# A change to a kernel

A Trainium2 kernel in raw Bass. Each change is traced through the code before it is run; then its result is given, and at the end why.

## The inputs

The reference program's inputs, by name, type and shape:

~~~text
x: float32 [3125, 256]
src: int32 [50000]
dst: int32 [50000]
edge_weight: float32 [50000]
L0_gnn_eps: float32 []
L0_gnn_W1: float32 [256, 512]
L0_gnn_b1: float32 [512]
L0_gnn_g1: float32 [512]
L0_gnn_beta1: float32 [512]
L0_gnn_W2: float32 [512, 1024]
L0_gnn_b2: float32 [1024]
L0_gnn_g2: float32 [1024]
L0_gnn_beta2: float32 [1024]
L0_gnn_W3: float32 [1024, 512]
L0_gnn_b3: float32 [512]
L0_gnn_g3: float32 [512]
L0_gnn_beta3: float32 [512]
L0_gnn_W4: float32 [512, 256]
L0_gnn_b4: float32 [256]
L0_ffn_router_w1: float32 [256, 128]
L0_ffn_router_b1: float32 [128]
L0_ffn_router_w2: float32 [128, 6]
L0_ffn_router_b2: float32 [6]
L0_ffn_expert_w1: float32 [6, 256, 256]
L0_ffn_expert_b1: float32 [6, 256]
L0_ffn_expert_w2: float32 [6, 256, 256]
L0_ffn_expert_b2: float32 [6, 256]
L0_ffn_expert_w3: float32 [6, 256, 256]
L0_ffn_expert_b3: float32 [6, 256]
L1_gnn_kernel: float32 [256, 256]
L1_gnn_bias: float32 [256]
L1_ffn_attention_mask: float32 [8, 1, 1, 128]
L1_ffn_wr: float32 [256, 1]
L1_ffn_br: float32 [1]
L1_ffn_w1: float32 [256, 1024]
L1_ffn_b1: float32 [1024]
L1_ffn_w2: float32 [1024, 256]
L1_ffn_b2: float32 [256]
L2_gnn_W1l: float32 [512, 256]
L2_gnn_b1: float32 [512]
L2_gnn_W1r: float32 [512, 256]
L2_gnn_W2l: float32 [256, 512]
L2_gnn_b2: float32 [256]
L2_gnn_W2r: float32 [256, 512]
L2_ffn_W_gat: float32 [256, 16]
L2_ffn_att_src: float32 [4, 4]
L2_ffn_att_dst: float32 [4, 4]
L2_ffn_b_gat: float32 [16]
L2_ffn_ln_gamma: float32 [16]
L2_ffn_ln_beta: float32 [16]
L2_ffn_W1: float32 [4, 256, 512]
L2_ffn_b1: float32 [4, 512]
L2_ffn_W2: float32 [4, 512, 256]
L2_ffn_b2: float32 [4, 256]
L2_ffn_edge_index: int32 [2, 32768]
L3_gnn_W: float32 [256, 256]
L3_gnn_b: float32 [256]
L3_ffn_gate_w: float32 [256, 16]
L3_ffn_gate_b: float32 [16]
L3_ffn_w1: float32 [16, 256, 512]
L3_ffn_b1: float32 [16, 512]
L3_ffn_w2: float32 [16, 512, 256]
L3_ffn_b2: float32 [16, 256]
L3_ffn_gamma: float32 [256]
L3_ffn_beta: float32 [256]
~~~

## The kernel

This version passes the check below. Parts that the changes do not touch are left out, as marked.

~~~python
from contextlib import ExitStack
import numpy as np
import concourse.bass as bass
import concourse.mybir as mybir
F32 = mybir.dt.float32
I32 = mybir.dt.int32
U32 = mybir.dt.uint32
ALU = mybir.AluOpType
ACT = mybir.ActivationFunctionType
AX = mybir.AxisListType
N = 3125
P = 125
NT = N // P
# ... lines 14 to 46 left out
class Steps:
    def __init__(self, eng, sem):
        self.eng, self.sem, self.n, self.turn = eng, sem, 0, 0
    def done(self, ins):
        ins.then_inc(self.sem, 1)
        self.n += 1
    def then(self, ins):
        self.done(ins)
        self.eng.wait_ge(self.sem, self.turn + self.n)
# ... lines 56 to 58 left out
    def lag(self, ins, behind):
        self.done(ins)
        self.eng.wait_ge(self.sem, self.turn + self.n - behind)
    def all(self):
        self.eng.wait_ge(self.sem, self.turn + self.n)
    def enter(self, i, each):
        self.first, self.each, self.turn = self.n, each, i * each
    def leave(self, turns):
        assert self.n == self.first + self.each, (self.n - self.first, self.each)
        self.n, self.turn = self.first + self.each * turns, 0
# ... lines 69 to 102 left out
    def take(self, *shape, rows=LANES, dtype=None):
        words = int(np.prod(shape))
        assert self.at + words <= self.end, (self.at, words, self.end)
        v = self.t[0:rows, self.at:self.at + words]
        self.at += words
        if dtype is not None:
            v = v.bitcast(dtype)
        if len(shape) == 2:
            v = v.rearrange("p (a b) -> p a b", a=shape[0])
        elif len(shape) == 3:
            v = v.rearrange("p (a b c) -> p a b c", a=shape[0], b=shape[1])
        return v
def over(ap, n):
    return ap.unsqueeze(2).to_broadcast([ap.shape[0], ap.shape[1], n])
def across(ap, n):
    return ap.unsqueeze(1).to_broadcast([ap.shape[0], n, ap.shape[1]])
def constants(nc, ctx, arena):
# ... lines 120 to 122 left out
    c = {
        "ident": sb("ident", [LANES, LANES]),
        "ones": sb("ones", [LANES, LANES]),
        "before": early.take(LANES),
        "after": sb("after", [LANES, LANES]),
        "zeros": arena[:, YT_AT:YT_AT + ZEROS],
        "lane": sb("lane", [LANES, LANES]),
# ... lines 130 to 134 left out
    with Phase(nc, "const") as ph:
        s = ph.sem("set")
        block = ph.block()
        @block.gpsimd
        def _(pool):
            st = Steps(pool, s)
            pool.memset(c["ident"], 0.0).then_inc(s, 1)
            pool.memset(c["ones"], 1.0).then_inc(s, 1)
            pool.memset(c["before"], 0.0).then_inc(s, 1)
            pool.iota(c["lane_i"], pattern=[[1, LANES]], base=0, channel_multiplier=0).then_inc(s, 1)
            pool.iota(c["tile_i"], pattern=[[1, T_MAIN]], base=0, channel_multiplier=0).then_inc(s, 1)
            st.n = 5
            pool.wait_ge(s, 5)
            st.done(pool.affine_select(out=c["ident"], in_=c["ident"], compare_op=ALU.not_equal, fill=1.0,
                                       base=0, pattern=[[-1, LANES]], channel_multiplier=1))
            st.done(pool.affine_select(out=c["before"], in_=c["before"], compare_op=ALU.is_ge, fill=1.0,
                                       base=0, pattern=[[-1, LANES]], channel_multiplier=1))
            st.done(pool.affine_select(out=c["after"], in_=c["ones"], compare_op=ALU.is_ge, fill=0.0,
                                       base=-1, pattern=[[-1, LANES]], channel_multiplier=1))
            pool.wait_ge(s, 8)
        @block.vector
        def _(dve):
            dve.wait_ge(s, 5)
            dve.tensor_copy(c["lane"], c["lane_i"])
            dve.tensor_copy(c["tile"], c["tile_i"])
            dve.memset(c["zeros"], 0.0)
    return c
class Scatter:
    def __init__(self, c, a, parts, n_each, table):
        self.dma, self.table, self.parts, self.n_each = c["pool_dma"], table, parts, n_each
        self.turns, self.at = n_each // STEP, 0
        assert self.turns * STEP == n_each
        self.place(a)
    def place(self, a):
        self.rec = a.take(self.n_each, 4, rows=self.parts)
        self.slot = a.take(self.n_each, rows=self.parts, dtype=I32)
        self.rec_ring = a.take(2, GROUP, 4, rows=self.parts)
        self.slot_ring = a.take(2, GROUP, rows=self.parts, dtype=I32)
    def run(self, ph, pool, turns=None):
        turns = self.turns - self.at if turns is None else turns
        copied = ph.sem("ring_copied")
        counts = ph.sem("ring_turns")
        def turn(i, at, first=False):
            for h in range(2):
                if not first:
                    self.dma.wait(pool, h, at * GROUP)
                of = (at * 2 + h) * GROUP
                pool.tensor_copy(self.rec_ring[:, h, :, :], self.rec[:, bass.ds(of, GROUP), :])
                pool.tensor_copy(self.slot_ring[:, h, :], self.slot[:, bass.ds(of, GROUP)]).then_inc(copied, 1)
                pool.wait_ge(copied, i * 2 + (h + 1))
                pool.sem_inc(counts, 1)
                for j in range(GROUP):
                    pool.indirect_dma_start(
                        self.table,
                        bass.IndirectOffsetOnAxis(ap=self.slot_ring[:, h, j:j + 1].bitcast(U32), axis=0),
                        self.rec_ring[:, h, j, :], None).then_inc(self.dma.sems[h], 16)
        first = 0
        if self.at == 0:
            turn(0, 0, first=True)
            first = 1
        if turns > first:
            with pool.Fori(first, turns) as i:
                turn(i, i + self.at)
        self.at += turns
        if self.at == self.turns:
            for h in range(2):
                self.dma.wait(pool, h, self.turns * GROUP)
                self.dma.finished(h, self.turns * GROUP)
def beside_work(ph, block, job):
    if job is not None:
        @block.gpsimd
        def _(pool):
            job[0].run(ph, pool, job[1])
def bucket_sort(nc, name, c, arena, key, other, weight, parts, tiles, place_scale, scatter, places, spill=None, beside=None,
                clear=None):
    n_each = key.shape[0] // parts
    table, rec, slot_i = scatter.table, scatter.rec, scatter.slot
    a = Arena(arena, X_AT, EARLY_AT)
    key_i = a.take(n_each, rows=parts, dtype=I32)
    oth_i = a.take(n_each, rows=parts, dtype=I32)
    wgt = a.take(n_each, rows=parts)
    key_f = a.take(n_each, rows=parts)
    bucket = a.take(n_each, rows=parts)
    slot_f = a.take(n_each, rows=parts)
    shared = a.take(NT * max(n_each, tiles))
    hot = shared[0:parts, 0:NT * n_each].rearrange("p (b i) -> p b i", b=NT)
    run = a.take(2, n_each, rows=parts)
    pads = a.take(tiles, 4)
    total = a.take(NT, rows=parts)
    count = a.take(NT)
    tiles_of = a.take(NT)
    upto = a.take(NT)
    first = a.take(NT)
    cmp = shared[0:1, 0:NT * tiles].rearrange("p (t b) -> p t b", b=NT)
    place_f = a.take(tiles, rows=1)
    with Phase(nc, name) as ph:
        loaded = ph.sem("edges_loaded")
        step = ph.sem("dve_step")
        counted = ph.sem("counted")
        padded = ph.sem("pads_set")
        table_clear = ph.sem("table_clear")
        slots_ready = ph.sem("slots_ready")
        cleared = ph.sem("clear_done")
        spilled = ph.sem("spilled")
        ps = ph.psum("sums", [LANES, 2, 512])
        block = ph.block()
        @block.sync
        def _(sp):
            view = lambda v: v.rearrange("(p i) -> p i", p=parts)
            sp.dma_start(key_i, view(key)).then_inc(loaded, 16)
            sp.dma_start(oth_i, view(other)).then_inc(loaded, 16)
            if weight is not None:
                sp.dma_start(wgt, view(weight)).then_inc(loaded, 16)
            sp.wait_ge(padded, 1)
            sp.dma_start(table.rearrange("(p t) c -> p (t c)", p=LANES),
                         pads.rearrange("p t c -> p (t c)")).then_inc(table_clear, 16)
            sp.wait_ge(table_clear, 16)
            if clear is not None:
                words = clear.shape[0] * D // LANES
                view = clear.rearrange("(p r) d -> p (r d)", p=LANES)
                for at in range(0, words, ZEROS):
                    sp.dma_start(view[:, at:at + ZEROS], c["zeros"]).then_inc(cleared, 16)
                sp.wait_ge(cleared, 16 * (words // ZEROS))
        @block.vector
        def _(dve):
            st = Steps(dve, step)
            dve.memset(pads, 0.0).then_inc(step, 1)
            st.n = 1
            dve.wait_ge(step, 1)
            dve.memset(pads[:, :, 1], -1.0).then_inc(padded, 1)
            dve.wait_ge(loaded, 32 if weight is None else 48)
            st.then(dve.tensor_copy(key_f, key_i))
            st.then(dve.tensor_scalar(bucket, key_f, -float(P // 2), 1.0 / P, ALU.add, ALU.mult))
            st.then(dve.tensor_scalar_add(bucket, bucket, ROUND))
            st.then(dve.tensor_scalar_add(bucket, bucket, -ROUND))
            st.done(dve.tensor_copy(rec[:, :, 0].bitcast(I32), oth_i))
            st.done(dve.tensor_copy(rec[:, :, 3].bitcast(I32), key_i))
            if weight is None:
                st.done(dve.memset(rec[:, :, 2], 0.0))
# ... lines 274 to 284 stand in the diff
            st.then(dve.tensor_scalar_add(tiles_of, tiles_of, ROUND))
            st.then(dve.tensor_scalar_add(tiles_of, tiles_of, -ROUND))
            st.then(dve.tensor_tensor_scan(upto, c["ones"][:, 0:NT], tiles_of, 0.0, ALU.mult, ALU.add))
# ... lines 288 to 301 stand in the diff
            st.then(dve.tensor_reduce(place_f, cmp, AX.X, ALU.add))
            st.then(dve.tensor_scalar(places, place_f, float(NT - 1), float(place_scale), ALU.min, ALU.mult))
        @block.tensor
        def _(pe):
            pe.wait_ge(step, 1 + 8 + NT)
            pe.matmul(ps[:, 0, 0:NT], c["ones"][0:parts, :], total, start=True, stop=True)
            pe.matmul(ps[:, 1, 0:NT], c["before"][0:parts, :], total, start=True, stop=True).then_inc(counted, 1)
        beside_work(ph, block, beside)
        if spill is None:
            return
        @block.scalar
        def _(act):
            act.wait_ge(slots_ready, 1)
            for to, of in zip(spill, (flat(rec), slot_i)):
                act.dma_start(to, of).then_inc(spilled, 16)
            act.wait_ge(spilled, 32)
def degrees(nc, name, c, a, scatter, degree, beside):
    parts, n_each = scatter.parts, scatter.n_each
    bf16 = mybir.dt.bfloat16
    key = a.take(n_each, rows=parts)
    bucket = a.take(n_each, rows=parts)
    by_target = a.take(2, GROUP * P // 2, rows=parts).bitcast(bf16).rearrange("p h (g c) -> p h g c", g=GROUP)
    by_bucket = a.take(2, GROUP * 13, rows=parts).bitcast(bf16).rearrange("p h (g c) -> p h g c", g=GROUP)
    with Phase(nc, name) as ph:
        step, ready, used = (ph.sem(x) for x in ("dve_step", "group_ready", "group_used"))
        ps = ph.psum("deg", [LANES, 512])
        block = ph.block()
        beside_work(ph, block, beside)
        @block.vector
        def _(dve):
            st = Steps(dve, step)
            st.then(dve.tensor_copy(key, scatter.rec[:, :, 3].bitcast(I32)))
            st.then(dve.tensor_tensor(bucket, key, scatter.rec[:, :, 1], ALU.subtract))
            st.then(dve.tensor_scalar_mul(bucket, bucket, 1.0 / P))
            st.then(dve.tensor_scalar_add(bucket, bucket, ROUND))
            st.then(dve.tensor_scalar_add(bucket, bucket, -ROUND))
            with dve.Fori(0, scatter.turns) as i:
                for h in range(2):
                    dve.wait_ge(used, i * 2 + (h + 1))
                    at = (i * 2 + h) * GROUP
                    dve.tensor_tensor(by_target[:, h, :, :], over(scatter.rec[:, bass.ds(at, GROUP), 1], P),
                                      across(c["lane"][0:parts, 0:P], GROUP), ALU.is_equal)
                    dve.tensor_tensor(by_bucket[:, h, :, 0:NT], over(bucket[:, bass.ds(at, GROUP)], NT),
                                      across(c["lane"][0:parts, 0:NT], GROUP), ALU.is_equal).then_inc(ready, 1)
            dve.wait_ge(used, 2 * scatter.turns + 2)
            st.then(dve.tensor_copy(degree, ps[0:P, 0:NT]))
        @block.tensor
        def _(pe):
            pe.sem_inc(used, 2)
            def turn(i, first=False, final=False):
                for h in range(2):
                    pe.wait_ge(ready, i * 2 + (h + 1))
                    for j in range(GROUP):
                        last = pe.matmul(ps[0:P, 0:NT], by_target[:, h, j, :], by_bucket[:, h, j, 0:NT],
                                         start=(first and h == 0 and j == 0), stop=(final and h == 1 and j == GROUP - 1))
                    last.then_inc(used, 1)
            turn(0, first=True)
            with pe.Fori(1, scatter.turns - 1) as i:
                turn(i)
            turn(scatter.turns - 1, final=True)
def records(view, table):
    return view, table.rearrange("(t p) c -> p t c", p=LANES)
def load(nc, name, loads):
    with Phase(nc, name) as ph:
        s = ph.sem("loaded")
        block = ph.block()
        @block.sync
        def _(sp):
            for to, of in loads:
                sp.dma_start(to, of).then_inc(s, 16)
            sp.wait_ge(s, 16 * len(loads))
def graph_sum(nc, name, c, arena, rows, rec, places, acc, tiles, weighted, bias=None, arrived=(), table=None):
    a = Arena(arena, TMP_AT, REC_AT)
    msg = a.take(RING, GROUP, D)
    hot = a.take(RING, GROUP, P)
    own = a.take(RING, GROUP, 4)
    bodies = tiles // (RING * GROUP)
    with Phase(nc, name) as ph:
        turns = ph.sem("pool_turns")
        idx_ready = [ph.sem(f"idx_ready{h}") for h in range(RING)]
# ... lines 382 to 385 left out
        step = ph.sem("dve_step")
# ... lines 387 to 391 left out
        def _(sp):
            if bias is not None:
                sp.dma_start(bias[0], bias[1].unsqueeze(0).to_broadcast([P, D])).then_inc(bias_loaded, 16)
# ... lines 395 to 403 left out
        def _(act):
            with act.Fori(0, bodies) as i:
                if table is not None:
                    act.wait_ge(loaded, i * 16 + 16)
                for h in range(RING):
                    act.wait_ge(summed, i * QUADS + (2 * h + 2))
                    act.copy(own[:, h, :, :], rec[:, bass.ds((i * RING + h) * GROUP, GROUP), :])\
                       .then_inc(idx_ready[h], 1)
        @block.gpsimd
        def _(pool):
            with pool.Fori(0, bodies) as i:
# ... lines 415 to 423 left out
        def _(pe):
            pe.sem_inc(summed, QUADS)
            with pe.Fori(0, bodies) as i:
                for h in range(RING):
                    pe.wait_ge(hot_ready[h], i + 1)
                    gathered.wait(pe, h, i * GROUP + GROUP)
                    for q in range(2):
                        pe.wait_ge(freed, i * QUADS + (2 * h + q + 1))
                        for j in range(4):
                            t = 4 * q + j
                            last = pe.matmul(ps[0:P, q, j, :], hot[:, h, t, :], msg[:, h, t, :],
# ... lines 435 to 439 left out
        def _(dve):
# ... lines 441 to 447 left out
            def one_hot(i, h):
                dve.wait_ge(summed, i * QUADS + (2 * h + 2))
                dve.wait_ge(idx_ready[h], i + 1)
                if weighted:
                    for j in range(GROUP):
                        hit = dve.tensor_scalar(hot[:, h, j, :], c["lane"][:, 0:P], own[:, h, j, 1:2], own[:, h, j, 2:3],
                                                ALU.is_equal, ALU.mult)
                else:
                    hit = dve.tensor_tensor(hot[:, h, :, :], over(own[:, h, :, 1], P), across(c["lane"][:, 0:P], GROUP),
                                            ALU.is_equal)
                hit.then_inc(hot_ready[h], 1)
            def add_group(i, h):
                _, place = nc.values_load_multi_w_load_instructions(
                    places[0:1, bass.ds((i * RING + h) * GROUP, GROUP)], engines=(mybir.EngineType.DVE,),
                    min_val=0, max_val=(NT - 1) * D)
                for q in range(2):
                    dve.wait_ge(summed, i * QUADS + (QUADS + 2 * h + q + 1))
                    for j in range(4):
                        to = acc[:, bass.ds(place[4 * q + j], D)]
# ... lines 467 to 470 left out
            with dve.Fori(0, bodies - 1) as i:
                st.enter(i, RING * GROUP)
# ... lines 473 to 475 left out
            st.leave(bodies - 1)
# ... lines 477 to 483 left out
def to_features(nc, name, c, arena, y, yt, prepare, table=None, loads=(), roots=None, beside=None, later=(), arrived=(),
                combine=None, product=None):
    with Phase(nc, name) as ph:
        loaded = ph.sem("loaded")
        step = ph.sem("dve_step")
# ... lines 489 to 502 left out
        def _(sp):
            for to, of in loads:
                sp.dma_start(to, of).then_inc(loaded, 16)
            if product is not None:
                w, w_dram, bias, out, out_table = product
                sp.dma_start(w, w_dram.rearrange("(k p) f -> p k f", p=LANES)).then_inc(weights, 16)
                if bias is not None:
                    sp.dma_start(bias[0], bias[1].unsqueeze(0).to_broadcast([P, D])).then_inc(weights, 16)
# ... lines 511 to 536 left out
            def take(first, n):
                for t in range(first, first + n):
                    dve.wait_ge(multiplied, t + 1)
                    of = ps[0:P, 4 + t % 4, 0:D]
                    if bias is None:
                        dve.tensor_copy(out[:, t, :], of).then_inc(taken, 1)
                    else:
                        dve.tensor_tensor(out[:, t, :], bias[0], of, ALU.add).then_inc(taken, 1)
# ... lines 545 to 601 left out
def row_statistics(dve, st, x, stats, mean, root, spare, tiles=range(NT), before=None):
    for t in tiles:
        if before is not None:
            before(t)
        st.done(dve.bn_stats(stats[:, t, :], x[:, t, :]))
    st.all()
# ... lines 608 to 617 left out
def layer_norm(nc, name, c, arena, x, y, yt, table=None, loads=(), beside=None, plus=None, later=(), arrived=(),
               combine=None, a=None, product=None):
# ... lines 620 to 622 left out
    def prepare(dve, st, quad_ready, asked, rooted, take=None):
# ... lines 624 to 645 left out
        for q, (first, n) in enumerate(quads()):
# ... lines 647 to 656 left out
    to_features(nc, name, c, arena, y, yt, prepare, table, loads, roots=root, beside=beside,
                later=later, arrived=arrived, combine=combine, product=product)
def dense(nc, name, products, bias, out, func, stats=None, beside=None):
    m = out.shape[1]
    with Phase(nc, name) as ph:
# ... lines 662 to 674 left out
        def _(pe):
            pe.wait_ge(loaded, 16 * len(products) + 16)
            def chunk(n, at, cols):
                for fo in range(m):
                    pe.wait_ge(free, n * m + (fo + 1))
                    parts = [(rhs, w, k) for rhs, w, _ in products for k in range(w.shape[1])]
                    for i, (rhs, w, k) in enumerate(parts):
                        last = pe.matmul(ps[:, fo, 0:cols], w[:, k, fo * LANES:(fo + 1) * LANES],
                                         rhs[:, k, bass.ds(at, cols)], start=(i == 0), stop=(i == len(parts) - 1))
                    last.then_inc(multiplied, 1)
            with pe.Fori(0, FULL) as n:
# ... lines 686 to 688 left out
        def _(act):
# ... lines 690 to 693 left out
            def chunk(n, at, cols):
                for fo in range(m):
                    act.wait_ge(multiplied, n * m + (fo + 1))
                    act.activation(out[:, fo, bass.ds(at, cols)], ps[:, fo, 0:cols], func,
                                   bias=bias[0][:, fo:fo + 1]).then_inc(free, 1)
            with act.Fori(0, FULL) as n:
# ... lines 700 to 702 left out
        def _(dve):
            if stats is None:
                return
            def chunk(n, at, cols):
                for fo in range(m):
                    dve.wait_ge(free, n * m + (m + fo + 1))
                    dve.bn_stats(stats[:, fo, bass.ds(n * 6, 6)], out[:, fo, bass.ds(at, cols)])
            with dve.Fori(0, FULL) as n:
                chunk(n, n * CHUNK, CHUNK)
            chunk(FULL, FULL * CHUNK, N - FULL * CHUNK)
def batch_norm_elu(nc, name, a, h, stats, gamma, beta, beside=None, later=()):
# ... lines 714 to 717 left out
    with Phase(nc, name) as ph:
        loaded = ph.sem("loaded")
        step = ph.sem("dve_step")
# ... lines 721 to 736 left out
        def _(dve):
            st = Steps(dve, step)
            for f in range(m):
                st.done(dve.bn_aggr(mv[:, f, :], stats[:, f, :]))
# ... lines 741 to 765 left out
def project(nc, name, ht, w, w_dram, out, bias=None, add=False, table=None, arrives={}, later=()):
    with Phase(nc, name) as ph:
# ... lines 768 to 770 left out
        step = ph.sem("dve_step")
# ... lines 772 to 777 left out
        def _(sp):
            sp.dma_start(w, w_dram.rearrange("(k p) f -> p k f", p=LANES)).then_inc(loaded, 16)
            if bias is not None:
                sp.dma_start(bias[0], bias[1].unsqueeze(0).to_broadcast([P, D])).then_inc(loaded, 16)
# ... lines 782 to 816 left out
def experts(nc, name, c, a, yt, target, hidden, last_w, gates, bias_gates, last_b, count, func, beside=None):
# ... lines 818 to 840 left out
    with Phase(nc, name) as ph:
# ... lines 842 to 850 left out
        step = ph.sem("dve_step")
# ... lines 852 to 863 left out
        def _(sp):
            sp.dma_start(lb_sb, last_b).then_inc(small_loaded, 16)
            with sp.Fori(0, turns) as i:
                for h in range(2):
                    e = i * 2 + h
                    sp.wait_ge(multiplied[-1], i * per_turn + (h + 1) * len(pairs))
                    for j, (w, b) in enumerate(hidden):
                        sp.dma_start(w_sb[j][:, h, :, :],
                                     w[bass.ds(e, 1), :, :].rearrange("e (k p) f -> p (e k) f", p=LANES))\
                            .then_inc(loaded[h], 16)
                        with nc.allow_non_contiguous_dma(reason="a column of biases"):
                            sp.dma_start(b_sb[j][:, h, :], b[bass.ds(e, 1), :].rearrange("e (m p) -> p (e m)", p=LANES))\
                                .then_inc(loaded[h], 16)
                    sp.dma_start(wl_sb[:, h, :, :],
                                 last_w[bass.ds(e, 1), :, :].rearrange("e (k p) f -> p (e k) f", p=LANES))\
                        .then_inc(loaded[h], 16)
        @block.tensor
        def _(pe):
# ... lines 882 to 898 left out
            with pe.Fori(0, turns) as i:
# ... lines 900 to 932 left out
        def _(act):
# ... lines 934 to 938 left out
            with act.Fori(0, turns) as i:
# ... lines 940 to 951 left out
        def _(dve):
            st = Steps(dve, step)
            for t in range(NT):
                dve.wait_ge(b_m, t + 1)
                st.done(dve.tensor_tensor(target[:, t, :], target[:, t, :], ps_o[0:P, t % OUT_BANKS, 0, :], ALU.add))
            dve.wait_ge(step, NT)
            dve.sem_inc(added, per_turn)
            with dve.Fori(0, turns) as i:
                dve.wait_ge(added, i * per_turn + per_turn)
                for h in range(2):
                    dve.tensor_copy(gate[:, h, :], gates[:, :, bass.ds(i * 2 + h, 1)].rearrange("p t e -> p (t e)"))\
# ... lines 963 to 973 left out
PAIR_TILE = 256
# ... lines 975 to 979 left out
def send_to_experts(nc, name, c, a, y, one, two, slots, expert_of, table):
# ... lines 981 to 983 left out
    run = a.take(NT, e, rows=P)
    total = a.take(e, rows=P)
    tiles_of, upto, first = a.take(e), a.take(e), a.take(e)
# ... lines 987 to 991 left out
    before = a.take(LANES)
    with Phase(nc, name) as ph:
        step, counted, ready, set_ = (ph.sem(x) for x in ("dve_step", "counted", "slots_ready", "constants_set"))
# ... lines 995 to 999 left out
        def _(dve):
# ... lines 1001 to 1003 left out
            tt_total = dve.tensor_reduce(total, both.rearrange("p t e -> p e t"), AX.X, ALU.add)
# ... lines 1005 to 1009 left out
            st.then(dve.tensor_tensor_scan(upto, c["ones"][:, 0:e], tiles_of, 0.0, ALU.mult, ALU.add))
# ... lines 1011 to 1013 left out
            for x in range(e):
                st.done(dve.tensor_tensor_scan(run[:, :, x], c["ones"][0:P, 0:NT], both[:, :, x], first[0:P, x:x + 1],
                                               ALU.mult, ALU.add))
            st.all()
            for i, pick in enumerate((one, two)):
                st.then(tt(both, pick, run, ALU.mult))
# ... lines 1020 to 1028 left out
        def _(pe):
            pe.wait_ge(totals, 1)
            pe.wait_ge(set_, 4)
            pe.matmul(ps[:, 0, 0:e], c["ones"][0:P, :], total, start=True, stop=True)
            pe.matmul(ps[:, 1, 0:e], before[0:P, :], total, start=True, stop=True).then_inc(counted, 1)
# ... lines 1034 to 1048 left out
def run_experts(nc, name, c, a, table, expert_of, hidden, last, out_table, func):
# ... lines 1050 to 1065 left out
    with Phase(nc, name) as ph:
        weights = [[ph.sem(f"weights{s}_loaded{h}") for h in range(2)] for s in layers]
        last_weights = [ph.sem(f"last_weights_loaded{h}") for h in range(2)]
        rows = [ph.sem(f"rows_loaded{h}") for h in range(2)]
# ... lines 1070 to 1083 left out
        def _(sp):
            def load_rows(t, h):
                sp.dma_start(xs[h], rows_in[bass.ds(t, 1)].rearrange("t p s d -> p (t s) d")).then_inc(rows[h], 16)
            def load_tile(t, h, more=True):
                ex = sp.value_load(expert_of[0:1, bass.ds(t, 1)], min_val=0, max_val=e - 1)
                for s in layers:
# ... lines 1090 to 1092 left out
                    sp.dma_start(w_sb[s][h], w[bass.ds(ex, 1), :, :].rearrange("e (k p) f -> p (e k) f", p=LANES))\
                      .then_inc(weights[s][h], 16)
                    with nc.allow_non_contiguous_dma(reason="a column of biases"):
                        sp.dma_start(b_sb[s][h], b[bass.ds(ex, 1), :].rearrange("e (m p) -> p (e m)", p=LANES))\
# ... lines 1097 to 1102 left out
                sp.dma_start(wl_sb[h], last[0][bass.ds(ex, 1), :, :].rearrange("e (k p) f -> p (e k) f", p=LANES))\
                  .then_inc(last_weights[h], 16)
                sp.dma_start(bl_sb[h], last[1][bass.ds(ex, 1), :].to_broadcast([LANES, D]))\
                  .then_inc(last_weights[h], 16)
            load_rows(0, 0)
            with sp.Fori(0, turns - 1) as i:
# ... lines 1109 to 1113 left out
        def _(pe):
            def turn(t, h):
                pe.wait_ge(rows[h], (t - h) * 8 + 16)
                for s in range(2):
                    for k in range(DK):
                        done = pe.transpose(ps_t[:, k, s * LANES:(s + 1) * LANES], xs[h][:, s, k * LANES:(k + 1) * LANES],
                                            c["ident"])
                done.then_inc(turned, 1)
            def layer(s, t, h):
# ... lines 1123 to 1129 left out
                for m in range(units):
                    pe.wait_ge(hidden_written[s], t * units + (units + m + 1))
                    for k in range(ins[s]):
                        done = pe.matmul(ps_h[s][:, m, 0:PAIR_TILE], w_sb[s][h][:, k, m * LANES:(m + 1) * LANES],
                                         of[:, k, :], start=(k == 0), stop=(k == ins[s] - 1))
                    done.then_inc(multiplied[s], 1)
            def output(t, h):
# ... lines 1137 to 1139 left out
                for s in range(2):
                    for m in range(units):
                        done = pe.matmul(ps_o[:, h, s, :], hid[-1][h][:, m, s * LANES:(s + 1) * LANES], wl_sb[h][:, m, :],
                                         start=(m == 0), stop=(m == units - 1))
                done.then_inc(last_done, 1)
# ... lines 1145 to 1159 left out
            with pe.Fori(1, turns - 1) as i:
# ... lines 1161 to 1166 left out
        def _(act):
# ... lines 1168 to 1185 left out
            with act.Fori(0, turns - 1) as i:
# ... lines 1187 to 1191 left out
        def _(dve):
            dve.sem_inc(written, 2)
            with dve.Fori(0, turns) as i:
# ... lines 1195 to 1201 left out
        def _(pool):
            pool.sem_inc(counts, 2)
            def store(t, h):
                pool.wait_ge(written, t + 3)
                pool.dma_start(rows_out[bass.ds(t, 1)].rearrange("t p s d -> p (t s) d"), res[h])\
# ... lines 1207 to 1209 left out
            with pool.Fori(1, turns) as i:
# ... lines 1211 to 1221 left out
        self.rows = a.take(RING, 2, D, rows=P)
# ... lines 1223 to 1245 left out
def last_norm(nc, name, a, combine, x, y, gamma, beta, out):
# ... lines 1247 to 1249 left out
    with Phase(nc, name) as ph:
        loaded, step, asked, rooted, ready, stored = (
            ph.sem(s) for s in ("loaded", "dve_step", "root_asked", "root_ready", "quad_ready", "stored"))
# ... lines 1253 to 1255 left out
        def _(dve):
# ... lines 1257 to 1259 left out
            def normalize(q, first, n):
# ... lines 1261 to 1263 left out
                for t in range(first, first + n):
                    st.done(dve.tensor_scalar(y[:, t, :], y[:, t, :], mean[:, t:t + 1], root[:, t:t + 1],
                                              ALU.subtract, ALU.mult))
                st.all()
# ... lines 1268 to 1281 left out
        def _(sp):
            sp.dma_start(g, gamma.unsqueeze(0).to_broadcast([P, D])).then_inc(loaded, 16)
            sp.dma_start(b, beta.unsqueeze(0).to_broadcast([P, D])).then_inc(loaded, 16)
# ... lines 1285 to 1290 left out
def best_two(dve, st, c, scores, gates, tmp, asked, answered):
    e = scores.shape[2]
    rank, one, two, rest, m1, m2, exp, total = tmp
    pick = dve.tensor_tensor
    st.then(dve.tensor_scalar(rank, c["lane"][0:P, 0:e], -1.0, float(e), ALU.mult, ALU.add))
    def best(of, out, value):
        st.then(dve.tensor_reduce(value, of, AX.X, ALU.max))
        st.then(pick(out, of, over(value, e), ALU.is_equal))
        st.then(pick(out, out, across(rank, NT), ALU.mult))
        st.then(dve.tensor_reduce(total, out, AX.X, ALU.max))
        st.then(pick(out, out, over(total, e), ALU.is_equal))
# ... lines 1302 to 1306 left out
    st.then(dve.tensor_scalar_add(total, exp, 1.0))
    st.then(dve.reciprocal(total, total))
    st.then(pick(exp, exp, total, ALU.mult))
    if gates is not None:
        st.then(pick(one, one, over(total, e), ALU.mult))
# ... lines 1312 to 1314 left out
    return (a.take(e, rows=P), a.take(NT, e, rows=P), a.take(NT, e, rows=P), a.take(NT, e, rows=P),
            a.take(NT, rows=P), a.take(NT, rows=P), a.take(NT, rows=P), a.take(NT, rows=P))
def router(nc, name, c, a, src_t, w_dram, b_dram, scores, gates=None, softmax=False, picks=None):
# ... lines 1318 to 1321 left out
    top, total = a.take(NT, rows=P), a.take(NT, rows=P)
    tmp = picks or (best_two_places(a, e) if gates is not None else None)
    with Phase(nc, name) as ph:
        loaded = ph.sem("loaded")
        multiplied = ph.sem("multiplied")
        step = ph.sem("dve_step")
# ... lines 1328 to 1335 left out
        def _(sp):
            with nc.allow_non_contiguous_dma(reason="few scores: short rows"):
                sp.dma_start(w, w_dram.rearrange("(k p) e -> p k e", p=LANES)).then_inc(loaded, 16)
            sp.dma_start(b, b_dram.unsqueeze(0).to_broadcast([P, e])).then_inc(loaded, 16)
# ... lines 1340 to 1348 left out
        def _(dve):
# ... lines 1350 to 1353 left out
            if softmax:
# ... lines 1355 to 1357 left out
                st.then(dve.tensor_reduce(total, scores, AX.X, ALU.add))
                st.then(dve.reciprocal(total, total))
                st.then(dve.tensor_tensor(scores, scores, over(total, e), ALU.mult))
# ... lines 1361 to 1370 left out
def choose_half(nc, name, c, a, scores, gate, chosen, beside=None):
    each = a.take(NT, P, rows=P)
    row = a.take(N, rows=P)
# ... lines 1374 to 1376 left out
    with Phase(nc, name) as ph:
# ... lines 1378 to 1380 left out
        step = ph.sem("dve_step")
        ps = ph.psum("row", [LANES, len(quads()), 512])
# ... lines 1383 to 1385 left out
        def _(pe):
            pe.wait_ge(repeated, 1)
            for q, (t, n) in enumerate(quads()):
                for j in range(n):
                    last = pe.transpose(ps[0:P, q, j * P:(j + 1) * P], each[:, t + j, :], c["ident"][0:P, 0:P])
                last.then_inc(turned, 1)
        @block.scalar
        def _(act):
            for q, (t, n) in enumerate(quads()):
                act.wait_ge(turned, q + 1)
                act.copy(row[:, t * P:(t + n) * P], ps[0:P, q, 0:n * P]).then_inc(copied, 1)
        @block.vector
        def _(dve):
            st = Steps(dve, step)
            dve.tensor_copy(each, over(scores, P)).then_inc(repeated, 1)
            st.then(dve.memset(part, 0.0))
            dve.wait_ge(copied, len(quads()))
            for t in range(NT):
                own, lo, hi = scores[:, t:t + 1], t * P, (t + 1) * P
                if t > 0:
                    st.then(dve.tensor_scalar(spare[:, 0:lo], row[:, 0:lo], own, None, ALU.is_ge, ALU.add,
                                              accum_out=part[:, 0, t:t + 1]))
                st.then(dve.tensor_scalar(spare[:, lo:N], row[:, lo:N], own, None, ALU.is_gt, ALU.add,
                                          accum_out=part[:, 1, t:t + 1]))
                st.then(dve.scalar_tensor_tensor(spare[:, lo:hi], row[:, lo:hi], own, c["after"][0:P, 0:P],
                                                 ALU.is_equal, ALU.mult, accum_out=part[:, 2, t:t + 1]))
# ... lines 1412 to 1424 left out
def attention_scores(nc, name, c, arena, src_t, rec, places, w, picks, src_table):
# ... lines 1426 to 1446 left out
    hot = b.take(RING, GROUP, P)
    head = lambda v: v.rearrange("p t (h g) -> p t h g", h=HEADS)
    def node_terms():
        with Phase(nc, name + "_terms") as ph:
# ... lines 1451 to 1456 left out
            def _(sp):
                sp.dma_start(w_sb, w["W_gat"].rearrange("(k p) e -> p k e", p=LANES)).then_inc(loaded, 16)
                for i, n in enumerate(("att_src", "att_dst")):
                    sp.dma_start(att[:, i, :], w[n].rearrange("h g -> (h g)").unsqueeze(0)
                                 .to_broadcast([P, HEADS * GE])).then_inc(loaded, 16)
# ... lines 1462 to 1485 left out
    def maxima():
        z = Arena(arena, masked_at, YT_AT)
        quad = GROUP // 2
        miss = hot
# ... lines 1490 to 1494 left out
        with Phase(nc, name + "_max") as ph:
# ... lines 1496 to 1498 left out
            kept = ph.sem("groups_kept")
# ... lines 1500 to 1508 left out
            def _(pool):
                with pool.Fori(0, bodies) as i:
# ... lines 1511 to 1519 left out
            def _(act):
                def index(g, h):
                    act.copy(idx[:, h, :], rec[:, bass.ds(g * GROUP, GROUP), 0].bitcast(I32))\
# ... lines 1523 to 1526 left out
                def group(i, h, more):
                    g = i * RING + h
                    gathered.wait(act, h, i * GROUP + GROUP)
                    act.copy(edge[:, bass.ds(g * GROUP, GROUP), :], ring[:, h, :, 0:ROW]).then_inc(kept, 1)
# ... lines 1531 to 1540 left out
                    act.wait_ge(kept, g + 1)
# ... lines 1542 to 1545 left out
                with act.Fori(0, bodies - 1) as i:
# ... lines 1547 to 1551 left out
            def _(dve):
                st = Steps(dve, step)
                def mark(i, h):
                    dve.wait_ge(act_masked, i * units + (2 * h + 2))
                    of = rec[:, bass.ds((i * RING + h) * GROUP, GROUP), 1]
                    dve.tensor_tensor(miss[:, h, :, :], over(of, P), across(c["lane"][:, 0:P], GROUP),
# ... lines 1558 to 1569 left out
                def reduce(i, h, q):
                    u = 2 * h + q
                    dve.wait_ge(turned, i * units + (units + u + 1))
                    st.done(dve.tensor_reduce(new[:, q, :, :], ps[0:P, q, :, :].rearrange("p g (x e) -> p g x e", x=HEADS),
                                              AX.X, ALU.max))
                    _, place = nc.values_load_multi_w_load_instructions(
                        places[0:1, bass.ds((i * RING + h) * GROUP + quad * q, quad)],
                        engines=(mybir.EngineType.DVE,), min_val=0, max_val=(NT - 1) * STRIDE)
                    st.all()
                    dve.sem_inc(reduced, 1)
                    for j in range(quad):
                        to = flat(bests[:, j % ACCS, :, :])[:, bass.ds(place[j], HEADS)]
# ... lines 1582 to 1600 left out
                with dve.Fori(0, bodies - 1) as i:
                    st.enter(i, units * (1 + quad))
                    turn(i, True)
                st.leave(bodies - 1)
                turn(bodies - 1, False)
            @block.tensor
            def _(pe):
                pe.sem_inc(turned, units)
                with pe.Fori(0, bodies) as i:
# ... lines 1610 to 1620 left out
    def target_terms():
        rest = Arena(arena, a.at, YT_AT).take(NT, DST_ROW, rows=P)
        with Phase(nc, name + "_targets") as ph:
# ... lines 1624 to 1626 left out
            def _(dve):
                st = Steps(dve, step)
                tt = dve.tensor_tensor
                for x in range(1, ACCS):
                    st.then(tt(best[:, :, 0:HEADS], best[:, :, 0:HEADS], bests[:, x, :, 0:HEADS], ALU.max))
                    st.done(dve.memset(flat(all_sums[:, x, :, :]), 0.0))
# ... lines 1633 to 1641 left out
                st.done(dve.tensor_copy(ident_b, c["ident"]))
# ... lines 1643 to 1655 left out
    def target_rows():
# ... lines 1657 to 1659 left out
        hot_b = bf16(hot.rearrange("p a b c -> p (a b c)")[:, 0:RING * GROUP * P // 2], (RING, GROUP))
        bodies = T_GAT // (RING * GROUP)
        with Phase(nc, name + "_rows") as ph:
# ... lines 1663 to 1671 left out
            def _(dve):
                def one_hot(i, h):
                    dve.wait_ge(turned, i * RING + (h + 1))
                    dve.tensor_tensor(hot_b[:, h, :, :], over(rec[:, bass.ds((i * RING + h) * GROUP, GROUP), 1], P),
                                      across(c["lane"][:, 0:P], GROUP), ALU.is_equal).then_inc(hot_ready, 1)
                def take(i, h):
                    g = i * RING + h
                    dve.wait_ge(multiplied, g + 1)
                    dve.tensor_reduce(edge_dst[:, bass.ds(g * GROUP, GROUP), :],
                                      ps[:, h % 2, 0:GROUP * STRIDE].rearrange("p (g x w) -> p g w x", g=GROUP, x=PARTS),
                                      AX.X, ALU.add).then_inc(taken, 1)
# ... lines 1683 to 1685 left out
                with dve.Fori(0, bodies - 1) as i:
# ... lines 1687 to 1692 left out
            def _(act):
                with act.Fori(0, bodies) as i:
# ... lines 1695 to 1699 left out
            def _(pe):
# ... lines 1701 to 1706 left out
                def multiply(g, h):
                    _, place = nc.values_load_multi_w_load_instructions(
                        places[0:1, bass.ds(g * GROUP, GROUP)], engines=(mybir.EngineType.PE,),
# ... lines 1710 to 1712 left out
                    for j in range(GROUP):
                        last = pe.matmul(ps[:, h % 2, j * STRIDE:(j + 1) * STRIDE], hot_t[:, h % 2, j, :],
                                         flat(target_parts)[:, bass.ds(place[j], STRIDE)], start=True, stop=True)
                    last.then_inc(multiplied, 1)
                turn(0, 0)
                with pe.Fori(0, bodies - 1) as i:
# ... lines 1719 to 1748 left out
    def edge_sums():
        with Phase(nc, name + "_sum") as ph:
# ... lines 1751 to 1757 left out
            def _(dve):
                st = Steps(dve, step)
                st.ahead(ACCS)
                def one_hot(i, h):
                    dve.wait_ge(summed, i * RING + (h + 1))
                    of = rec[:, bass.ds((i * RING + h) * GROUP, GROUP), :]
                    dve.tensor_tensor(hot[:, h, :, :], over(of[:, :, 1], P), across(c["lane"][:, 0:P], GROUP),
                                      ALU.is_equal).then_inc(hot_ready, 1)
                def load_places(i, h):
                    return nc.values_load_multi_w_load_instructions(
                        places[0:1, bass.ds((i * RING + h) * GROUP, GROUP)],
                        engines=(mybir.EngineType.DVE,), min_val=0, max_val=(NT - 1) * STRIDE)[1]
                def add_group(i, h, place):
                    dve.wait_ge(summed, i * RING + (RING + h + 1))
                    for j in range(GROUP):
                        to = flat(all_sums[:, j % ACCS, :, :])[:, bass.ds(place[j], ROW)]
                        st.lag(dve.tensor_tensor(to, to, ps[0:P, h, j * ROW:(j + 1) * ROW], ALU.add), ACCS - 1)
                    st.all()
                for h in range(RING):
                    one_hot(0, h)
                with dve.Fori(0, bodies - 1) as i:
                    st.enter(i, RING * GROUP)
# ... lines 1780 to 1785 left out
                st.leave(bodies - 1)
# ... lines 1787 to 1789 left out
            def _(pe):
                pe.sem_inc(summed, RING)
                with pe.Fori(0, bodies) as i:
                    for h in range(RING):
                        pe.wait_ge(hot_ready, i * RING + (h + 1))
                        for j in range(GROUP):
                            last = pe.matmul(ps[0:P, h, j * ROW:(j + 1) * ROW], hot[:, h, j, :],
                                             edge[:, bass.ds((i * RING + h) * GROUP + j, 1), :]
                                             .rearrange("p a b -> p (a b)"), start=True, stop=True)
                        last.then_inc(summed, 1)
    def finish():
# ... lines 1801 to 1808 left out
        with Phase(nc, name + "_norm") as ph:
# ... lines 1810 to 1813 left out
            def _(sp):
                for i, n in enumerate(("b_gat", "ln_gamma", "ln_beta")):
                    sp.dma_start(par[:, i, :], w[n].unsqueeze(0).to_broadcast([P, k])).then_inc(loaded, 16)
# ... lines 1817 to 1857 left out
def residual_layers(nc, w, out):
# ... lines 1859 to 1863 left out
    rows = [dram(f"rows{i}", (N, D)) for i in range(5)]
# ... lines 1865 to 1867 left out
    with ExitStack() as ctx:
        arena = ctx.enter_context(nc.sbuf_tensor("arena", [LANES, ARENA], F32))[:, :]
# ... lines 1870 to 1887 left out
        def node(at, rows=P):
# ... lines 1889 to 1896 left out
        layer_norm(nc, "L0g_norm", c, arena, x, y, None, rows[0],
                   loads=[(x, x_view), (eps1, w["L0_gnn_eps"].unsqueeze(0).to_broadcast([P, 1]))],
# ... lines 1899 to 2031 left out
        step = ph.sem("dve_step")
# ... lines 2033 to 2058 left out
~~~

## The check

Each version is built for the chip and then run in the instruction-level simulator with its race detector on. The run must end, and the outputs must be finite and agree with the reference within bounds. A version can fail by a data race, a semaphore race, a deadlock, NaN or inf, wrong values, a read of memory that it has not written, or a refusal by the build. The simulator fills memory that was never written with NaN and refuses most reads of bytes that still belong to an earlier tile.

## Change 1, to the kernel above

~~~diff
--- before.py
+++ after.py
@@ -274,11 +274,9 @@
             else:
                 st.done(dve.tensor_copy(rec[:, :, 2], wgt))
             st.done(dve.scalar_tensor_tensor(rec[:, :, 1], bucket, -float(P), key_f, ALU.mult, ALU.add))
-            with dve.Fori(0, NT) as b:
-                dve.tensor_scalar(hot[:, bass.ds(b, 1), :].rearrange("p a i -> p (a i)"), bucket,
-                                  c["lane"][0:parts, bass.ds(b, 1)], None, ALU.is_equal, ALU.add,
-                                  accum_out=total[:, bass.ds(b, 1)]).then_inc(step, 1)
-            st.n += NT
+            for b in range(NT):
+                st.done(dve.tensor_scalar(hot[:, b, :], bucket, c["lane"][0:parts, b:b + 1], None,
+                                          ALU.is_equal, ALU.add, accum_out=total[:, b:b + 1]))
             dve.wait_ge(counted, 1)
             st.then(dve.tensor_copy(count, ps[:, 0, 0:NT]))
             st.then(dve.tensor_scalar(tiles_of, count, LANES / 2 - 0.5, 1.0 / LANES, ALU.add, ALU.mult))
@@ -288,14 +286,16 @@
             st.then(dve.tensor_tensor(first, upto, tiles_of, ALU.subtract))
             st.then(dve.tensor_scalar(first, first, float(LANES), -1.0, ALU.mult, ALU.add))
             st.then(dve.tensor_tensor(first[0:parts], first[0:parts], ps[0:parts, 1, 0:NT], ALU.add))
-            each = 2
-            with dve.Fori(0, NT) as b:
-                st.enter(b, each)
-                row = hot[:, bass.ds(b, 1), :].rearrange("p a i -> p (a i)")
-                st.then(dve.tensor_tensor_scan(run[:, 0, :], c["ones"][0:parts, 0:1].to_broadcast([parts, n_each]),
-                                               row, first[0:parts, bass.ds(b, 1)], ALU.mult, ALU.add))
-                st.then(dve.tensor_tensor(row, row, run[:, 0, :], ALU.mult))
-            st.leave(NT)
+            def number(b):
+                st.done(dve.tensor_tensor_scan(run[:, b % 2, :], c["ones"][0:parts, 0:1].to_broadcast([parts, n_each]),
+                                               hot[:, b, :], first[0:parts, b:b + 1], ALU.mult, ALU.add))
+            number(0)
+            for b in range(NT):
+                if b + 1 < NT:
+                    number(b + 1)
+                dve.wait_ge(step, st.n - (b + 1 < NT))
+                st.done(dve.tensor_tensor(hot[:, b, :], hot[:, b, :], run[:, b % 2, :], ALU.mult))
+            st.all()
             st.then(dve.tensor_reduce(slot_f, hot.rearrange("p b i -> p i b"), AX.X, ALU.add))
             dve.tensor_copy(slot_i, slot_f).then_inc(slots_ready, 1)
             st.then(dve.tensor_tensor(cmp, across(upto[0:1], tiles), over(c["tile"][0:1, 0:tiles], NT), ALU.is_le))
~~~

### Trace

1. Inventory of the diff.
 - Hunk 1: the `dve.Fori(0, NT)` over buckets becomes a Python loop with static `b`. Touched: `hot[:, b, :]`, `bucket`, `c["lane"][0:parts, b:b + 1]`, `total[:, b:b + 1]`, semaphore `step`, and `st.n`, now raised by `st.done`.
 - Hunk 2: the `Fori` with `st.enter`/`st.leave` becomes `number(0)` plus 25 unrolled turns. Touched: both halves of `run`, `hot[:, b, :]`, `first[0:parts, b:b + 1]`, `step`, an explicit `dve.wait_ge(step, st.n - (b + 1 < NT))`, and a closing `st.all()`.

2. Count of `step` up to hunk 1. `dve.memset(pads, 0.0)` gives 1 and `st.n = 1`. Then `key_f` 2, `bucket` 3, ROUND 4, -ROUND 5, `rec[:, :, 0]` 6, `rec[:, :, 3]` 7, `rec[:, :, 2]` 8 in either branch of `weight`, `rec[:, :, 1]` 9. NT is 3125 // 125 = 25.

3. Hunk 1 by hand. Trip b = 0 raises `step` to 10, b = 12 to 22, b = 24 to 34. The tensor engine waits `pe.wait_ge(step, 1 + 8 + NT)`, which is 34. Does any smaller count let it read `total` early? No: every increment rides on a vector instruction of one in-order queue, and 34 is reached only with the last column's instruction. `st.n` is 34, as the removed `st.n += NT` gave.

4. Operands of hunk 1. `hot` is the view `p b i` of `shared[0:parts, 0:NT * n_each]`, so `hot[:, b, :]` is [parts, n_each], the shape of `bucket`. The scalar pointer is [parts, 1] F32 from `c["lane"]`, written in the constants phase. `total[:, b:b + 1]` is [parts, 1], within NT columns. Static slices replace dynamic ones over the same bytes, still SBUF and starting at partition 0, so no pair of inputs starts in different quadrants.

5. Hazards inside hunk 1. `bucket` was finished by the wait at 5. The 25 instructions write disjoint rows of `hot` and disjoint columns of `total`, and read neither. `rec[:, :, 1]`, still possibly in flight, is a different area. Nothing needs a wait between them.

6. Between the hunks. `dve.wait_ge(counted, 1)` follows the two matmuls, which follow step 34, so all `hot` rows are complete before the vector engine goes on. Then `count` 35, `tiles_of` 36, ROUND 37, -ROUND 38, `upto` 39, and `first` three times 40, 41, 42, each through `st.then`. At the start of hunk 2, `st.n` is 42, `st.turn` is 0, and `first` is complete.

7. Hunk 2, first trips.
 - `number(0)`: scan into run half 0, `step` 43.
 - b = 0: `number(1)` into half 1, 44; wait at 44 - 1 = 43, so scan 0 is done; multiply `hot[0]` by half 0, 45.
 - b = 1: `number(2)` into half 0, 46; wait 45, so scan 1 (44) and multiply 0 (45) are done; multiply with half 1, 47.
 - b = 2: `number(3)` into half 1, 48; wait 47, so scan 2 (46) is done; multiply with half 0, 49.
 Every multiply reads a scan result that a wait has covered.

8. Middle and last trips. At b = 12, `number(13)` makes 42 + 14 + 12 = 68; wait 67; scan 12 was number 66, done; multiply 12 is 69. At b = 23, `number(24)` makes 90 and the wait is 89; scan 23 was number 88; the multiply is 91. At b = 24 the condition is False, so there is no scan and the wait is the full 91. Scan 24 was number 90, done. The multiply is 92, and `st.all()` waits for 92. The old code ended at 42 + 2 * 25 = 92 too.

9. Write after write on `run`. Scan b + 1 uses the half of scan b - 1. Scan b - 1 was waited for before multiply b - 1 was issued, and that comes earlier in the queue. Ordered by the semaphore.

10. Write after read on `run`. Is `number(2)` (46) allowed to overwrite half 0 while multiply 0 (45) may still be reading it? No wait stands between them: the last one was 43. The same adjacency recurs each turn, multiply b - 1 followed directly by scan b + 1. Both are on the vector engine. The Trainium skill, VectorE page, describes that queue as strict FIFO and says that after an op whose last input has been consumed, the next does not start until the pipe empties. Its warning concerns read after write: data still on its way out when the next op reads. Here the earlier instruction only reads the half, and the later one writes only after consuming its own inputs. The semaphore is missing, yet the reads precede the overwrite by engine order. How strictly the race detector treats this same-engine case is not shown by a printed line, so some risk stays.

11. A correction to the scope of step 10: multiply 0 also writes `hot[0]`. Does scan 2 or scan 1 touch that row? Scan b + 1 reads `hot[:, b + 1, :]`, whose contents were complete before hunk 2; multiply b writes only row b. No read after write on `hot`. In place, input and output of the multiply are the identical pattern, as in the old loop.

12. Semaphore discipline. In this phase only vector instructions raise `step`; the vector and tensor engines wait on it. A wait one behind the newest increment is the form `lag` uses too. In-order increments from one engine mean value 43 can only denote scan 0. No clear takes place here. No wait asks for more than the increments already queued ahead of it, so nothing can hang: 43 of 44, 45 of 46, 91 of 91.

13. Consumers. `slot_f` reduces `hot` after 92. `cmp` shares bytes with `hot` through `shared`, but is written after `st.then(tensor_reduce(slot_f, ...))`. `slots_ready` and `places` are unchanged. Values: `first[0:parts, b:b + 1]` seeds the scan and half `b % 2` is used by both scan and multiply, so numbering is the same as before.

14. Space and build. `run = a.take(2, n_each, rows=parts)` already holds both halves, so `b % 2` stays inside it; no allocation grows. The expression `st.n - (b + 1 < NT)` is an ordinary integer. `number` writes no outer name, it only calls `st.done`. The scan keeps its operand kinds, and its broadcast `c["ones"]` input is unchanged.

15. Weighing. Counts match the tensor engine's 34 and the old total of 92; both read-after-write paths are waited for. The riskiest new access is scan b + 1 overwriting the half that multiply b - 1 reads, closed by vector queue order rather than a semaphore; if it were judged unsafe, the result would be a reported data race. The forecast is a pass.

Verdict before the run: it passes the check (chance of passing: 88 in 100).

### Result

The version failed with a data race.

~~~text
RaceCondition: Single-core race (core 0)
WRITE(arena) without proper synchronization with prior op READ(arena) which is DVE instruction #49, but this WRITE is only synchronized with DVE instructions through #47.
Prior Instruction I-157 : DVE TensorTensor wait:S[sort_dst_dve_step]>=43 out=[dt.float32@arena_set+27850:[[50450, 125], [1, 400]]] in=[dt.float32@arena_set+27850:[[50450, 125], [1, 400]], dt.float32@arena_set+38250:[[50450, 125], [1, 400]]] op=AluOpType.mult  update:S[sort_dst_dve_step]++1
Current Instruction I-158 : DVE TensorScalarPtr out=[dt.float32@arena_set+38250:[[50450, 125], [1, 400]]] in=[dt.float32@ones_set:[[128, 125], [0, 400]], dt.float32@arena_set+40816:[[50450, 125], [1, 1]], dt.float32@arena_set+28650:[[50450, 125], [1, 400]]] op0=AluOpType.mult reverse0=False op1=AluOpType.add reverse1=False apply_transpose=False is_tensor_scalar_addr=False is_scalar_tensor_tensor=True is_tensor_tensor_scan=True negate_second_output=False  update:S[sort_dst_dve_step]++1
~~~

## Trying a fix

Step 10 found this overwrite but trusted queue order. I-157 is multiply 0, reading `run` half 0 at +38250; I-158 is scan 2, writing it. Instruction #47 is scan 0, `step` 43; #49 is multiply 0, `step` 45. Scan `b + 1` needs a wait covering multiply `b - 1`.

~~~diff
--- before.py
+++ after.py
@@ -292,7 +292,7 @@
             number(0)
             for b in range(NT):
+                st.all()
                 if b + 1 < NT:
                     number(b + 1)
-                dve.wait_ge(step, st.n - (b + 1 < NT))
                 st.done(dve.tensor_tensor(hot[:, b, :], hot[:, b, :], run[:, b % 2, :], ALU.mult))
             st.all()
~~~

Each turn now waits at 43, 45, 47 and so on to 91, before scan `b + 1` is issued. That covers scan `b` and multiply `b - 1`, so both uses of `run` are ordered. Scan `b + 1` and multiply `b` now stand without a wait between them, on different halves and rows. The final count stays 92. The remaining risk is a later fault that this race hid. Chance of passing: 95 in 100.

The patched version passed the check.

The run confirms that the waits close the race, and shows no second fault; the patched version was not run on a chip. The patch cures it: one order beyond need is scan 1 waiting for scan 0. Both halves and the unrolled loop stay, and scan `b + 1` and multiply `b` now stand without a wait between them. The forecast puts waits "to 91, before scan `b + 1` is issued"; the wait for 91 precedes only multiply 24.

## Why change 1 failed

The rule comes from the message: a write after a read, both by vector compute instructions, needs a wait or an explicit drain that covers the reader, and the place of both in one queue does not supply it. In the passing kernel `st.then` after the multiply covered it, before the next scan reused `run[:, 0, :]`.

Whether a chip would be harmed is unclear. The VectorE page describes a pipe flush between ops, says an op that is not held starts earlier, and measures stale data for a read after a write.

The trace in hindsight. Step 10 went wrong. It found the exact pair, "multiply b - 1 followed directly by scan b + 1", and then closed it with "the reads precede the overwrite by engine order". It took the flush from the VectorE page and left out that page's statement that a next op which is not held starts earlier. Its words "strict FIFO" for the VectorE queue come from the TensorE and PSUM pages.

The printed code pointed the other way. The removed loop put `st.then` after the multiply, whose only later conflict on `run[:, 0, :]` is the next scan's overwrite. The helper `lag` likewise offers a wait that trails by a chosen count. Step 15 then ranked this open pair as closed "by vector queue order".

The counts of steps 2 to 8 hold, and so do steps 9 and 11: each scan was waited for before its half was rewritten, and `hot` rows do not cross. The patched version keeps the same total of 92.

To carry over. When a Vector loop reuses a buffer, unrolled or not, check for each overwrite that some earlier wait value reaches the last reader of that slot, not only the last writer; queue order alone does not satisfy the race detector.
